# A change to a kernel

A Trainium2 kernel in Tile for eight cores. Each change is traced through the code before it is run; then its result is given, and at the end why.

## The inputs

From the reference program:

~~~python
kernel_name = 'mk_seq_postln_d1_jaxref_r8_99d7b2'
~~~

The reference program's inputs, by name, type and shape, before any split over the cores:

~~~text
L0_attn_x: bfloat16 [32, 256, 128]
L0_attn_qkv_w: bfloat16 [384, 128]
L0_attn_qkv_b: bfloat16 [384]
L0_attn_proj_w: bfloat16 [128, 128]
L0_attn_proj_b: bfloat16 [128]
L0_ffn_ln1_w: bfloat16 [128]
L0_ffn_c_attn_w: bfloat16 [128, 384]
L0_ffn_c_proj_w: bfloat16 [128, 128]
L0_ffn_ln2_w: bfloat16 [128]
L0_ffn_router_w: bfloat16 [128, 8]
L0_ffn_w1: bfloat16 [128, 2048]
L0_ffn_w2: bfloat16 [2048, 128]
~~~

## The kernel

This version passes the check below.

~~~python
import math
import numpy as np
import ml_dtypes
from concourse import mybir
import concourse.bass as bass
BF = mybir.dt.bfloat16
F16 = mybir.dt.float16
F32 = mybir.dt.float32
U32 = mybir.dt.uint32
ALU = mybir.AluOpType
ACTF = mybir.ActivationFunctionType
AX = mybir.AxisListType
NB = 4
SC = 1.0 / math.sqrt(8.0)
EPS = 1e-5
RL_MIN, RL_MAX = 1e-30, 1e30
def input_shard_spec():
    return {"L0_attn_x": (("core_a", "core_b", "hbm"), None, None)}
def _consts():
    bf = ml_dtypes.bfloat16
    c = {}
    perm = np.zeros((128, 256), np.float32)
    perm[:, :128] = np.eye(128)
    for i in range(64):
        perm[2 * i + 1, 128 + 2 * i] = -1.0
        perm[2 * i, 128 + 2 * i + 1] = 1.0
    pos = np.arange(256, dtype=np.float64)
    inv = 1.0 / 10000.0 ** (np.arange(0, 8, 2) / 8.0)
    ang = pos[:, None] * inv[None, :]
    cos = np.repeat(np.cos(ang), 2, axis=1)
    sin = np.repeat(np.sin(ang), 2, axis=1)
    cs = np.stack([cos[:, ::1], sin[:, ::1]], 1).reshape(2, 128, 16).transpose(1, 0, 2).reshape(128, 32)
    r = np.arange(128)
    mk = np.zeros((128, 6), np.float32)
    for j in range(2):
        mk[:, j] = (r // 16) % 2 == j
    for j in range(4):
        mk[:, 2 + j] = (r // 8) % 4 == j
    hm = np.zeros((128, 8, 8), np.float32)
    for h in range(8):
        hm[h * 16 : h * 16 + 8, h, :] = 1.0
    iota = np.tile(np.arange(8, dtype=np.float32), (128, 1))
    c["cf"] = np.concatenate([cs, mk, hm.reshape(128, 64), iota], 1).astype(np.float32)
    tri = (r[None, :] >= r[:, None]).astype(np.float32)
    pool = np.zeros((128, 8), np.float32)
    pool[r, r % 8] = 1.0
    ones0 = np.zeros((128, 128), np.float32)
    ones0[0] = 1.0
    c["cb"] = np.concatenate([np.eye(128, dtype=np.float32), perm, ones0], 1).astype(bf)
    c["cb2"] = np.concatenate([np.tile(tri, (1, 4)), pool], 1).astype(bf)
    il = np.zeros((128, 2, 2, 128), np.float16)
    for t in range(2):
        for s in range(2):
            for p in range(128):
                q = 2 * p + s - 128 * t
                if 0 <= q < 128:
                    il[q, t, s, p] = 1.0
    c["ch"] = np.concatenate([np.eye(128, dtype=np.float16), il.reshape(128, 512)], 1)
    return c
def kernel(tc, ins, outs):
    nc = tc.nc
    out = outs[0]
    ins = {k: v[tuple(slice(None) for _ in v.shape)] for k, v in ins.items()}
    x = ins["L0_attn_x"]
    cst = {k: nc.inline_tensor(v, name="c_" + k) for k, v in _consts().items()}
    V, S, G, T, SY = nc.vector, nc.scalar, nc.gpsimd, nc.tensor, nc.sync
    with (
        tc.sbuf_pool(name="const", bufs=1) as cp,
        tc.sbuf_pool(name="pers", bufs=1) as pp,
        tc.sbuf_pool(name="work", bufs=3) as wp,
        tc.sbuf_pool(name="ptile", bufs=7) as ptp,
        tc.sbuf_pool(name="hpool", bufs=6) as hp,
        tc.psum_pool(name="psS", bufs=2) as psS,
        tc.psum_pool(name="psA", bufs=1) as psA,
        tc.psum_pool(name="psM", bufs=2) as psM,
        tc.psum_pool(name="psZ", bufs=1) as psZ,
    ):
        def load(name, ap, shape, dt, eng=SY):
            t = cp.tile(shape, dt, name=name)
            eng.dma_start(out=t[:], in_=ap)
            return t
        xs = pp.tile([128, 8, 128], BF, name="xs")
        xr = x.rearrange("b (t p) c -> p b t c", p=128)
        xsv = xs[:].rearrange("p (b t) c -> p b t c", t=2)
        SY.dma_start(out=xsv[:, 0], in_=xr[:, 0])
        cb = load("cb", cst["cb"][:, :], [128, 512], BF, S)
        qkvw = cp.tile([128, 3, 128], BF, name="qkvw")
        SY.dma_start(out=qkvw[:], in_=ins["L0_attn_qkv_w"].rearrange("(k p) c -> p k c", p=128))
        braw = cp.tile([1, 512], BF, name="braw")
        qkvb = ins["L0_attn_qkv_b"]
        S.dma_start(out=braw[:, 0:384], in_=qkvb.unsqueeze(0))
        cf = load("cf", cst["cf"][:, :], [128, 110], F32, S)
        ch = load("ch", cst["ch"][:, :], [128, 640], F16)
        cb2 = load("cb2", cst["cb2"][:, :], [128, 520], BF)
        SY.dma_start(out=xsv[:, 1:4], in_=xr[:, 1:4])
        ident, perm, ones0 = cb[:, 0:128], cb[:, 128:384], cb[:, 384:512]
        ident16, ilv = ch[:, 0:128], ch[:, 128:640].rearrange("p (t s q) -> p t s q", t=2, s=2)
        csv, mk, hm, iota8 = cf[:, 0:32].rearrange("p (t k d) -> p t k d", t=2, k=2), cf[:, 32:38], cf[:, 38:102], cf[:, 102:110]
        tri, pool8 = cb2[:, 0:512], cb2[:, 512:520]
        bvcol = cp.tile([128, 1], BF, name="bvcol")
        SY.dma_start(out=bvcol[:], in_=qkvb[256:384].unsqueeze(1))
        pw = cp.tile([128, 128], BF, name="pw")
        SY.dma_start(out=pw[:], in_=ins["L0_attn_proj_w"][:, :])
        pbraw = cp.tile([1, 128], BF, name="pbraw")
        SY.dma_start(out=pbraw[:], in_=ins["L0_attn_proj_b"].unsqueeze(0))
        lnw = cp.tile([128, 2], BF, name="lnw")
        SY.dma_start(out=lnw[:, 0:1], in_=ins["L0_ffn_ln1_w"].unsqueeze(1))
        SY.dma_start(out=lnw[:, 1:2], in_=ins["L0_ffn_ln2_w"].unsqueeze(1))
        caw = cp.tile([128, 384], BF, name="caw")
        SY.dma_start(out=caw[:], in_=ins["L0_ffn_c_attn_w"][:, :])
        cpw = cp.tile([128, 128], BF, name="cpw")
        SY.dma_start(out=cpw[:], in_=ins["L0_ffn_c_proj_w"][:, :])
        rtw = cp.tile([128, 8], BF, name="rtw")
        SY.dma_start(out=rtw[:], in_=ins["L0_ffn_router_w"][:, :])
        w1 = cp.tile([128, 2048], BF, name="w1")
        SY.dma_start(out=w1[:], in_=ins["L0_ffn_w1"][:, :])
        w2 = cp.tile([128, 16, 128], BF, name="w2")
        SY.dma_start(out=w2[:], in_=ins["L0_ffn_w2"].rearrange("(k p) c -> p k c", p=128))
        lnwf = cp.tile([128, 2], F32, name="lnwf")
        mhalf = cp.tile([128, 2], F32, name="mhalf")
        econ = cp.tile([128, 2], F32, name="econ")
        caws = cp.tile([128, 384], F16, name="caws")
        w1s = cp.tile([128, 2048], F16, name="w1s")
        rtws = cp.tile([128, 8], F16, name="rtws")
        sh1 = cp.tile([128, 1], F32, name="sh1")
        sh2 = cp.tile([128, 1], F32, name="sh2")
        brow = cp.tile([128, 512], BF, name="brow")
        va = []
        for i in range(8):
            t = pp.tile([128, 2, 16, 9], F16, name=f"va{i}")
            va.append(t)
        rl_all = pp.tile([128, 8, 32], F32, name="rl_all")
        xT = pp.tile([128, 8, 128], BF, name="xT")
        wcat = cp.tile([128, 512], BF, name="wcat")
        wv = cp.tile([128, 128], BF, name="wv")
        pwT = cp.tile([128, 128], F16, name="pwT")
        prow = cp.tile([128, 128], F16, name="prow")
        qka = [pp.tile([128, 2, 32, 16], F16, name=f"qka{i}") for i in range(2)]
        kwa = [pp.tile([128, 2, 16, 16], F16, name=f"kwa{i}") for i in range(2)]
        cna = [pp.tile([128, 2, 16, 16], F16, name=f"cna{i}") for i in range(2)]
        kq1 = [pp.tile([128, 2, 4, 256], F16, name=f"kq1{i}") for i in range(3)]
        kq2 = [pp.tile([128, 4, 256], F16, name=f"kq2{i}") for i in range(4)]
        qms = [pp.tile([128, 2, 2, 256], F16, name=f"qm{i}") for i in range(3)]
        qm2s = [pp.tile([128, 4, 256], F16, name=f"qm2{i}") for i in range(3)]
        x1s = [pp.tile([128, 2, 128], F16, name=f"x1{i}") for i in range(4)]
        xn1T = [pp.tile([128, 2, 128], F16, name=f"xn1T{i}") for i in range(4)]
        xn2T = [pp.tile([128, 2, 128], F16, name=f"xn2T{i}") for i in range(4)]
        z2s = [pp.tile([128, 2, 128], F16, name=f"z2{i}") for i in range(4)]
        gates = [pp.tile([128, 8, 2], F32, name=f"gt{i}") for i in range(4)]
        fins = [pp.tile([128, 258 if i == 2 else 256], BF, name=f"fin{i}") for i in range(4)]
        everys = [pp.tile([128, 8, 258 if i == 2 else 256], BF, name=f"every{i}") for i in range(4)]
        avs, zps = {}, {}
        sh0 = cp.tile([128, 1], F32, name="sh0")
        cmask = cp.tile([128, 128], F32, name="cmask")
        sel = cp.tile([128, 16, 128], BF, name="sel")
        onec = cp.tile([128, 1], BF, name="onec")
        def qka_init(i, eng):
            eng.memset(qka[i][:], 0.0)
            eng.memset(qka[i][:, :, 16:32, 8:9], 1.0)
        def rstd(dst, var, n):
            e = wp.tile([128, n], F32, name="rse")
            G.tensor_scalar(out=e[:], in0=var, scalar1=EPS, scalar2=1.0, op0=ALU.add, op1=ALU.mult)
            G.tensor_tensor(out=dst, in0=e[:], in1=mhalf[:, 0:n], op=ALU.pow)
        def prep_late():
            G.memset(prow[:], 0.0)
            G.tensor_copy(out=lnwf[:], in_=lnw[:])
            pt = psM.tile([128, 128], BF, name="m")
            T.transpose(pt[:], pw[:], ident)
            V.tensor_copy(out=pwT[:], in_=pt[:])
            yield
            pt = psM.tile([1, 128], F32, name="m")
            T.matmul(pt[:], lhsT=bvcol[:], rhs=pwT[:], start=True, stop=True)
            V.tensor_tensor(out=prow[0:1, :], in0=pt[:], in1=pbraw[:], op=ALU.add)
            G.tensor_scalar(out=caws[:], in0=caw[:], scalar1=lnwf[:, 0:1], scalar2=1.0, op0=ALU.mult, op1=ALU.mult)
            yield
        def prep_moe():
            G.tensor_scalar(out=rtws[:], in0=rtw[:], scalar1=lnwf[:, 1:2], scalar2=1.0, op0=ALU.mult, op1=ALU.mult)
            for k in range(8):
                G.tensor_scalar(out=w1s[:, 256 * k : 256 * k + 256], in0=w1[:, 256 * k : 256 * k + 256],
                                scalar1=lnwf[:, 1:2], scalar2=1.0, op0=ALU.mult, op1=ALU.mult)
                yield
        def zero(eng, *aps):
            for ap in aps:
                eng.memset(ap, 0.0)
                yield
        def stageA1(b, exact=False):
            qk, kw, cn, kq, vb = qka[b % 2], kwa[b % 2], cna[b % 2], kq1[b % 3], va[b]
            E = V if b == 0 else G
            copy = S.copy if b < 2 else V.tensor_copy
            pt = psM.tile([128, 2, 128], BF, name="m")
            for t in range(2):
                T.transpose(pt[:, t, :], xs[:, 2 * b + t, :], ident)
            V.tensor_copy(out=xT[:, 2 * b : 2 * b + 2, :], in_=pt[:])
            if b == 0:
                pt = psM.tile([128, 512], F32, name="m")
                for k in range(2):
                    T.matmul(pt[:, 256 * k : 256 * k + 256], lhsT=qkvw[:, k, :], rhs=perm, start=True, stop=True)
                for k in range(2):
                    (V.tensor_copy if k == 0 else S.copy)(
                        out=wcat[:].rearrange("p (s k c) -> p k s c", s=2, k=2)[:, k],
                        in_=pt[:].rearrange("p (k s c) -> p k s c", s=2, k=2)[:, k],
                    )
            yield
            for t in range(2):
                ps = psM.tile([128, 512], F32, name="m")
                T.matmul(ps[:], lhsT=xT[:, 2 * b + t, :], rhs=wcat[:], start=True, stop=False)
                T.matmul(ps[:], lhsT=ones0, rhs=brow[:], start=False, stop=True)
                t1 = wp.tile([128, 32, 8], F32, name="t1")
                t2 = wp.tile([128, 32, 8], F32, name="t2")
                for k, tk in enumerate((t1, t2)):
                    V.tensor_tensor(
                        out=tk[:], in0=ps[:, 256 * k : 256 * k + 256].rearrange("p (h d) -> p h d", d=8),
                        in1=csv[:, t, k, :].unsqueeze(1).to_broadcast([128, 32, 8]), op=ALU.mult)
                E.tensor_tensor(out=qk[:, t, :, 0:8], in0=t1[:], in1=t2[:], op=ALU.add)
                if b > 0:
                    yield
            if b == 0:
                pt = psZ.tile([128, 128], BF, name="z")
                T.transpose(pt[:], qkvw[:, 2, :], ident)
                S.copy(out=wv[:], in_=pt[:])
            kk = qk[:, :, 16:32, 0:8]
            sq = wp.tile([128, 2, 16, 8], F32, name="sq")
            E.tensor_tensor(out=sq[:], in0=kk, in1=kk, op=ALU.mult)
            if b > 0:
                yield
            if b > 1:
                yield
            ps = psM.tile([128, 4, 256], F16, name="m")
            for t in range(2):
                for k in range(4):
                    T.transpose(
                        ps[:, k, 128 * t : 128 * t + 128],
                        qk[:, t, 8 * k : 8 * k + 8, :].rearrange("p h e -> p (h e)"), ident16)
            qkT = wp.tile([128, 4, 256], F16, name="qkT")
            copy(out=qkT[:], in_=ps[:])
            if not exact:
                n1 = wp.tile([128, 32], F32, name="n1")
                n2 = wp.tile([128, 32], F32, name="n2")
                n3 = wp.tile([128, 32], F32, name="n3")
                if b > 1:
                    yield
                V.tensor_reduce(out=n1[:], in_=sq[:].rearrange("p t h d -> p (t h) d"), axis=AX.X, op=ALU.add)
                V.tensor_tensor(out=n2[:], in0=n1[:], in1=n1[:], op=ALU.mult)
                V.tensor_scalar(out=n3[:], in0=n2[:], scalar1=40000.0, scalar2=None, op0=ALU.add)
                V.reciprocal(out=n3[:], in_=n3[:])
                V.tensor_tensor(out=n2[:], in0=n2[:], in1=n3[:], op=ALU.mult)
                for t in range(2):
                    E.tensor_tensor(
                        out=kw[:, t, :, 0:8], in0=qk[:, t, 16:32, 0:8],
                        in1=n2[:, 16 * t : 16 * t + 16].unsqueeze(2).to_broadcast([128, 16, 8]), op=ALU.mult)
            for g in range(4):
                (S.copy if b == 0 else V.tensor_copy)(
                    out=kq[32 * g : 32 * g + 32, :, g, :], in_=qkT[32 * g : 32 * g + 32, 2:4, :])
            qc = qkT[:, 0:2, :]
            if not exact:
                yield
                if b > 0:
                    yield
                ps = psM.tile([128, 2, 8], F32, name="m")
                for u in range(2):
                    for t in range(2):
                        T.matmul(ps[:, u, :], lhsT=kw[:, t, 8 * u : 8 * u + 8, :].rearrange("p h e -> p (h e)"),
                                 rhs=pool8, start=(t == 0), stop=(t == 1))
                kg = wp.tile([128, 2, 8, 8], F16, name="kg")
                for u in range(2):
                    V.tensor_tensor(
                        out=kg[:, u, :, :], in0=ps[:, u, :].unsqueeze(1).to_broadcast([128, 8, 8]),
                        in1=hm.rearrange("p (h g) -> p h g", g=8), op=ALU.mult)
                if b > 0:
                    yield
                ps = psM.tile([128, 2, 2, 64], F32, name="m")
                for t in range(2):
                    for u in range(2):
                        T.matmul(ps[:, t, u, :], lhsT=qkT[:, u, 128 * t : 128 * t + 128],
                                 rhs=kg[:, u, :, :].rearrange("p h g -> p (h g)"), start=True, stop=True)
                V.tensor_reduce(
                    out=cn[:, :, :, 8], in_=ps[:].rearrange("p t u (h g) -> p t (u h) g", g=8),
                    axis=AX.X, op=ALU.max, negate=True)
                if b > 0:
                    yield
                ps = psM.tile([128, 2, 256], F16, name="m")
                for t in range(2):
                    for u in range(2):
                        T.transpose(ps[:, u, 128 * t : 128 * t + 128],
                                    cn[:, t, 8 * u : 8 * u + 8, :].rearrange("p h e -> p (h e)"), ident16)
                qct = wp.tile([128, 2, 256], F16, name="qc")
                V.tensor_tensor(out=qct[:], in0=ps[:], in1=qkT[:, 0:2, :], op=ALU.add)
                qc = qct[:]
            for j in range(2):
                V.tensor_scalar(out=qms[b % 3][:, :, j, :], in0=qc, scalar1=mk[:, j : j + 1], scalar2=None, op0=ALU.mult)
            if b > 1:
                yield
            ps = psM.tile([128, 2, 128], F32, name="m")
            for t in range(2):
                T.matmul(ps[:, t, :], lhsT=xT[:, 2 * b + t, :], rhs=wv[:], start=True, stop=True)
            copy(out=vb[:, :, :, 0:8], in_=ps[:].rearrange("p t (h d) -> p t h d", d=8))
            yield
        def add_shift(dst, h, ex, q0, last):
            for k, part in enumerate(ex):
                rhs = part[:, q0:256]
                if len(dst.shape) == 3:
                    rhs = rhs.rearrange("p (t q) -> p t q", t=2)
                T.matmul(dst, lhsT=sel[:, h, :], rhs=rhs, start=False, stop=last and k == 1)
        def row_max(b, causal):
            nm = wp.tile([128, 2, 16], F32, name="nm", bufs=1)
            for t in range(2):
                for c in range(4):
                    ps = psS.tile([128, 4, 256], F32, name="s")
                    for e in range(4):
                        if causal:
                            T.matmul(ps[:, e, :], lhsT=qm2s[b % 3][:, e, 128 * t : 128 * t + 128], rhs=kq2[b][:, c, :],
                                     start=True, stop=True)
                        else:
                            u, g, j = c // 2, 2 * (c % 2) + e // 2, e % 2
                            T.matmul(ps[:, e, :], lhsT=qms[b % 3][:, u, j, 128 * t : 128 * t + 128],
                                     rhs=kq1[b % 3][:, u, g, :], start=True, stop=True)
                    src, n = ps, 256
                    if causal:
                        src, n = wp.tile([128, 4, 256], F32, name="cs4", bufs=1), 128 * (t + 1)
                        if t:
                            V.tensor_copy(out=src[:, :, 0:128], in_=ps[:, :, 0:128])
                        V.tensor_tensor(out=src[:, :, 128 * t : n], in0=ps[:, :, 128 * t : n],
                                        in1=cmask[:].unsqueeze(1).to_broadcast([128, 4, 128]), op=ALU.add)
                    V.tensor_reduce(out=nm[:, t, 4 * c : 4 * c + 4], in_=src[:, :, 0:n], axis=AX.X, op=ALU.max, negate=True)
            hi = wp.tile([128, 2, 128], BF, name="nmh", bufs=1)
            lo = wp.tile([128, 2, 128], BF, name="nml", bufs=1)
            G.memset(hi[:], 0.0)
            G.memset(lo[:], 0.0)
            V.tensor_copy(out=hi[:, :, 0:16], in_=nm[:])
            V.tensor_tensor(out=lo[:, :, 0:16], in0=nm[:], in1=hi[:, :, 0:16], op=ALU.subtract)
            parts = []
            for k, src in enumerate((hi, lo)):
                ps = psM.tile([128, 2, 128], BF, name="m")
                for t in range(2):
                    T.transpose(ps[:, t, :], src[:, t, :], ident)
                d = wp.tile([128, 256], BF, name=f"nmT{k}", bufs=1)
                V.tensor_copy(out=d[:], in_=ps[:].rearrange("p t q -> p (t q)"))
                parts.append(d)
            return parts
        def exact_pass():
            G.memset(sh0[:], 0.0)
            G.memset(cmask[:], 0.0)
            G.affine_select(out=cmask[:], in_=cmask[:], pattern=[[-1, 128]], compare_op=ALU.is_ge, fill=-1e30,
                            base=0, channel_multiplier=1)
            for h in range(16):
                V.tensor_copy(out=sel[:, h, :], in_=ident[:, h : h + 1].to_broadcast([128, 128]))
            for b in range(NB):
                for _ in stageA1(b, exact=True):
                    pass
                ex = row_max(b, False)
                for i in range(8):
                    iterB1(b, i, ex)()
                for _ in stageC1(b):
                    pass
                ex = row_max(b, True)
                for i in range(8):
                    later, mask = iterB2(b, i, ex)
                    mask()
                    later()
                for _ in stageC2(b):
                    pass
                for q in range(4):
                    for f in iterD(b, q):
                        f()
                for _ in stageE(b):
                    pass
            for b in range(NB):
                store(b)
        def check_range():
            ok = wp.tile([128, 2, 256], F32, name="ok", bufs=1)
            rl = rl_all[:].rearrange("p s h -> p (s h)")
            G.tensor_scalar(out=ok[:, 0], in0=rl, scalar1=RL_MIN, scalar2=1.0, op0=ALU.is_gt, op1=ALU.mult)
            G.tensor_scalar(out=ok[:, 1], in0=rl, scalar1=RL_MAX, scalar2=1.0, op0=ALU.is_lt, op1=ALU.mult)
            yield
            yield
            V.tensor_reduce(out=fins[2][:, 256:257], in_=ok[:].rearrange("p a f -> p (a f)"), axis=AX.X, op=ALU.min)
            G.tensor_copy(out=fins[2][:, 257:258], in_=fins[2][:, 256:257])
            yield
        def newav(b):
            avs[b] = psA.tile([128, 2, 16, 9], F32, name="av")
        def iterB1(b, i, ex=None):
            u, g = i // 4, i % 4
            s = psS.tile([128, 2, 512], F32, name="s")
            for kb in range(2):
                T.matmul(s[:, kb, :], lhsT=kq1[b % 3][:, u, g, 128 * kb : 128 * kb + 128],
                         rhs=qms[b % 3][:, u, :, :].rearrange("p j q -> p (j q)"), start=True, stop=ex is None)
                for j in range(2 if ex else 0):
                    add_shift(s[:, kb, 256 * j : 256 * j + 256], 8 * u + 2 * g + j, ex, 0, j == 1)
            p = ptp.tile([128, 2, 2, 256], BF, name="p")
            S.activation(out=p[:].rearrange("p k j q -> p (k j q)"), in_=s[:].rearrange("p k q -> p (k q)"),
                         func=ACTF.Exp, bias=sh0[:, 0:1] if ex else sh1[:, 0:1], scale=SC)
            def later():
                if i == 0:
                    newav(b)
                av = avs[b]
                for j in range(2):
                    h = 8 * u + 2 * g + j
                    for qb in range(2):
                        for kb in range(2):
                            T.matmul(av[:, qb, h, :], lhsT=p[:, kb, j, 128 * qb : 128 * qb + 128],
                                     rhs=va[b][:, kb, h, :], start=(kb == 0), stop=(kb == 1))
            return later
        def iterB2(b, i, ex=None):
            g, jp = i // 2, i % 2
            vv, kq = va[4 + b], kq2[b]
            s = psS.tile([128, 1024], F32, name="s")
            q2 = qm2s[b % 3][:, 2 * jp : 2 * jp + 2, :]
            T.matmul(s[:, 0:512].rearrange("p (t j q) -> p t j q", t=2, j=2), lhsT=kq[:, g, 0:128],
                     rhs=q2.rearrange("p j (t q) -> p t j q", t=2), start=True, stop=ex is None)
            for j in range(2 if ex else 0):
                add_shift(s[:, 0:512].rearrange("p (t j q) -> p t j q", t=2, j=2)[:, :, j, :], 4 * g + 2 * jp + j, ex, 0, j == 1)
            T.matmul(s[:, 512:768].rearrange("p (j q) -> p j q", j=2), lhsT=kq[:, g, 128:256],
                     rhs=q2[:, :, 128:256], start=True, stop=ex is None)
            for j in range(2 if ex else 0):
                add_shift(s[:, 512 + 128 * j : 640 + 128 * j], 4 * g + 2 * jp + j, ex, 128, j == 1)
            p = ptp.tile([128, 3, 2, 128], BF, name="p")
            S.activation(out=p[:].rearrange("p a j q -> p (a j q)"), in_=s[:, 0:768], func=ACTF.Exp, bias=sh0[:, 0:1] if ex else sh2[:, 0:1], scale=SC)
            def mask():
                if jp == 0:
                    V.tensor_tensor(
                        out=p[:, 0:3:2, :, :].rearrange("p a j q -> p a (j q)"),
                        in0=p[:, 0:3:2, :, :].rearrange("p a j q -> p a (j q)"),
                        in1=tri.rearrange("p (a f) -> p a f", a=2), op=ALU.mult)
                else:
                    for a in (0, 2):
                        G.affine_select(
                            out=p[:, a, :, :], in_=p[:, a, :, :], pattern=[[0, 2], [1, 128]],
                            compare_op=ALU.is_ge, fill=0.0, base=0, channel_multiplier=-1)
            def later():
                if i == 0:
                    newav(4 + b)
                av = avs[4 + b]
                for j in range(2):
                    h = 4 * g + 2 * jp + j
                    T.matmul(av[:, 0, h, :], lhsT=p[:, 0, j, :], rhs=vv[:, 0, h, :], start=True, stop=True)
                    T.matmul(av[:, 1, h, :], lhsT=p[:, 1, j, :], rhs=vv[:, 0, h, :], start=True, stop=False)
                    T.matmul(av[:, 1, h, :], lhsT=p[:, 2, j, :], rhs=vv[:, 1, h, :], start=False, stop=True)
            return later, mask
        def iterD(b, q):
            xf = xn2T[b][:].rearrange("p t q -> p (t q)")
            s = psS.tile([128, 4, 256], F32, name="s")
            for f in range(4):
                T.matmul(s[:, f, :], lhsT=w1s[:, 128 * (4 * q + f) : 128 * (4 * q + f) + 128], rhs=xf, start=True, stop=True)
            h = hp.tile([128, 4, 256], F16, name="h")
            S.activation(out=h[:].rearrange("p f q -> p (f q)"), in_=s[:].rearrange("p f q -> p (f q)"), func=ACTF.Gelu)
            pr = hp.tile([128, 2, 2, 128], F16, name="pr")
            def later():
                ps = psM.tile([128, 2, 2, 128], F32, name="m")
                for e in range(2):
                    for t in range(2):
                        for f in range(2):
                            T.matmul(ps[:, e, t, :], lhsT=h[:, 2 * e + f, t:256:2],
                                     rhs=w2[:, 4 * q + 2 * e + f, :], start=(f == 0), stop=(f == 1))
                V.tensor_tensor(out=pr[:], in0=ps[:],
                                in1=gates[b][:, 2 * q : 2 * q + 2, :].unsqueeze(3).to_broadcast([128, 2, 2, 128]), op=ALU.mult)
                G.tensor_tensor(out=pr[:, 0], in0=pr[:, 0], in1=pr[:, 1], op=ALU.add)
            def last():
                if q == 0:
                    z = psZ.tile([128, 2, 128], F32, name="z") if b % 2 == 1 else psA.tile([128, 2, 128], F32, name="av")
                    zps[b] = z
                    for s2 in range(2):
                        for t in range(2):
                            T.matmul(z[:, s2, :], lhsT=ilv[:, t, s2, :], rhs=z2s[b][:, t, :], start=(t == 0 and s2 == 0), stop=False)
                z = zps[b]
                T.matmul(z[:].rearrange("p t c -> p (t c)"), lhsT=ident16, rhs=pr[:, 0].rearrange("p t c -> p (t c)"),
                         start=False, stop=(q == 3))
            return later, last
        def attn_norm(av, slot, yT):
            rl = rl_all[:, slot, :].rearrange("p (t h) -> p t h", t=2)
            V.reciprocal(out=rl, in_=av[:, :, :, 8])
            y = wp.tile([128, 2, 128], F16, name="y")
            V.tensor_tensor(
                out=y[:].rearrange("p t (h d) -> p (t h) d", d=8),
                in0=av[:].rearrange("p t h d -> p (t h) d")[:, :, 0:8],
                in1=rl_all[:, slot, :].unsqueeze(2).to_broadcast([128, 32, 8]), op=ALU.mult)
            yield
            ps = psM.tile([128, 2, 128], F16, name="m")
            for t in range(2):
                T.transpose(ps[:, t, :], y[:, t, :], ident16)
            V.tensor_copy(out=yT[:], in_=ps[:])
            yield
        def stats(src):
            st = wp.tile([128, 2, 6], F32, name="st")
            mv = wp.tile([128, 2, 2], F32, name="mv")
            for t in range(2):
                V.bn_stats(out=st[:, t, :], in_=src[:, t, :])
            for t in range(2):
                V.bn_aggr(out=mv[:, t, :], in_=st[:, t, :])
            r = wp.tile([128, 2], F32, name="r")
            rstd(r[:], mv[:, :, 1], 2)
            return mv, r
        def norm(dst, src, mv, r):
            for t in range(2):
                V.tensor_scalar(out=dst[:, t, :], in0=src[:, t, :], scalar1=mv[:, t, 0:1], scalar2=r[:, t : t + 1],
                                op0=ALU.subtract, op1=ALU.mult)
        def stageC1(b):
            yT = wp.tile([128, 2, 128], F16, name="yT")
            yield from attn_norm(avs[b], 2 * b, yT)
            z = psZ.tile([128, 2, 128], F32, name="z")
            for t in range(2):
                T.matmul(z[:, t, :], lhsT=yT[:, t, :], rhs=pwT[:], start=True, stop=False)
                T.matmul(z[:, t, :], lhsT=ident, rhs=xs[:, 2 * b + t, :], start=False, stop=False)
                T.matmul(z[:, t, :], lhsT=ones0, rhs=prow[:], start=False, stop=True)
            mv, r = stats(z)
            yield
            v2 = wp.tile([128, 2], F32, name="v2")
            G.tensor_tensor(out=v2[:], in0=r[:], in1=r[:], op=ALU.mult)
            G.tensor_scalar(out=v2[:], in0=v2[:], scalar1=-EPS, scalar2=1.0 + EPS, op0=ALU.mult, op1=ALU.add)
            yield
            r2 = wp.tile([128, 2], F32, name="r2")
            G.tensor_tensor(out=r2[:], in0=v2[:], in1=mhalf[:], op=ALU.pow)
            yield
            x1 = x1s[b]
            norm(x1, z, mv, r)
            xn = wp.tile([128, 2, 128], F16, name="xn")
            yield
            yield
            for t in range(2):
                V.tensor_scalar(out=xn[:, t, :], in0=x1[:, t, :], scalar1=r2[:, t : t + 1], scalar2=None, op0=ALU.mult)
            yield
            ps = psM.tile([128, 2, 128], F16, name="m")
            for t in range(2):
                T.transpose(ps[:, t, :], xn[:, t, :], ident16)
            xt = xn1T[b]
            V.tensor_copy(out=xt[:], in_=ps[:])
            yield
            xf = xt[:].rearrange("p t q -> p (t q)")
            ps = psM.tile([128, 2, 256], F32, name="m")
            for k in range(2):
                T.matmul(ps[:, k, :], lhsT=caws[:, 128 * k : 128 * k + 128], rhs=xf, start=True, stop=True)
            qk2 = wp.tile([128, 2, 256], F16, name="qk2")
            V.tensor_copy(out=qk2[:], in_=ps[:])
            for g in range(4):
                V.tensor_copy(out=kq2[b][32 * g : 32 * g + 32, g, :], in_=qk2[32 * g : 32 * g + 32, 1, :])
            for j in range(4):
                V.tensor_scalar(out=qm2s[b % 3][:, j, :], in0=qk2[:, 0, :], scalar1=mk[:, 2 + j : 3 + j], scalar2=None, op0=ALU.mult)
            yield
            ps = psM.tile([128, 2, 128], F32, name="m")
            for t in range(2):
                T.matmul(ps[:, t, :], lhsT=xt[:, t, :], rhs=caws[:, 256:384], start=True, stop=True)
            V.tensor_copy(out=va[4 + b][:, :, :, 0:8], in_=ps[:].rearrange("p t (h d) -> p t h d", d=8))
            yield
        def stageC2(b):
            yT = wp.tile([128, 2, 128], F16, name="yT")
            yield from attn_norm(avs[4 + b], 2 * b + 1, yT)
            z = psZ.tile([128, 2, 128], F32, name="z")
            for t in range(2):
                T.matmul(z[:, t, :], lhsT=yT[:, t, :], rhs=cpw[:], start=True, stop=False)
                T.matmul(z[:, t, :], lhsT=ident16, rhs=x1s[b][:, t, :], start=False, stop=True)
            mv, r = stats(z)
            V.tensor_tensor(out=z2s[b][:], in0=z[:], in1=x1s[b][:], op=ALU.add)
            yield
            yield
            yield
            xn = wp.tile([128, 2, 128], F16, name="xn")
            norm(xn, z, mv, r)
            yield
            ps = psM.tile([128, 2, 128], F16, name="m")
            for t in range(2):
                T.transpose(ps[:, t, :], xn[:, t, :], ident16)
            xt = xn2T[b]
            V.tensor_copy(out=xt[:], in_=ps[:])
            yield
            ps = psM.tile([128, 2, 8], F32, name="m")
            for t in range(2):
                T.matmul(ps[:, t, :], lhsT=xt[:].rearrange("p t q -> p (t q)")[:, t:256:2], rhs=rtws[:], start=True, stop=True)
            lg = wp.tile([128, 2, 8], F32, name="lg")
            V.tensor_copy(out=lg[:], in_=ps[:])
            mx = wp.tile([128, 2, 8], F32, name="mx")
            ix = wp.tile([128, 2, 8], U32, name="ix")
            for t in range(2):
                V.max(out=mx[:, t, :], in_=lg[:, t, :])
            d = wp.tile([128, 2], F32, name="gd")
            V.tensor_tensor(out=d[:], in0=mx[:, :, 1], in1=mx[:, :, 0], op=ALU.subtract)
            e2 = wp.tile([128, 2], F32, name="ge")
            G.tensor_tensor(out=e2[:], in0=econ[:], in1=d[:], op=ALU.pow)
            for t in range(2):
                V.max_index(out=ix[:, t, :], in_max=mx[:, t, :], in_values=lg[:, t, :])
            ixf = wp.tile([128, 2, 2], F32, name="ixf")
            V.tensor_copy(out=ixf[:], in_=ix[:, :, 0:2])
            yield
            if b < 3:
                yield
            g = wp.tile([128, 2, 2], F32, name="gg")
            g1 = wp.tile([128, 2], F32, name="g1")
            V.tensor_scalar(out=g1[:], in0=e2[:], scalar1=1.0, scalar2=None, op0=ALU.add)
            V.reciprocal(out=g[:, :, 0], in_=g1[:])
            V.tensor_tensor(out=g[:, :, 1], in0=e2[:], in1=g[:, :, 0], op=ALU.mult)
            gt = gates[b]
            gb = wp.tile([128, 8, 2], F32, name="gb")
            for t in range(2):
                G.tensor_scalar(out=gt[:, :, t], in0=iota8, scalar1=ixf[:, t, 0:1], scalar2=g[:, t, 0:1], op0=ALU.is_equal, op1=ALU.mult)
                G.tensor_scalar(out=gb[:, :, t], in0=iota8, scalar1=ixf[:, t, 1:2], scalar2=g[:, t, 1:2], op0=ALU.is_equal, op1=ALU.mult)
            G.tensor_tensor(out=gt[:], in0=gt[:], in1=gb[:], op=ALU.add)
            yield
        def stageE(b):
            mv, r = stats(zps[b])
            yield
            yield
            norm(fins[b][:, 0:256].rearrange("p (t c) -> p t c", t=2), zps[b], mv, r)
            yield
            send(b)
            yield
        def send(b):
            every, fin = everys[b], fins[b]
            with tc.collective(replica_groups=[list(range(8))], shared_outs=[every[:]], sems=1) as cc:
                (recv,) = cc.sems
                cc.remote_dma_broadcast_einops(
                    every[:], fin[:], remote_sem=recv, repeat="R p f -> S p R f")
                cc.wait_inc(recv, 16, acquire=[every[:]])
        def store(b):
            ov = out[:, :, :].rearrange("(r b) (p t) c -> b p r (t c)", b=NB, t=2)
            SY.dma_start(out=ov[b, :, 0:4], in_=everys[b][:, 0:4, 0:256])
            SY.dma_start(out=ov[b, :, 4:8], in_=everys[b][:, 4:8, 0:256])
        ET = mybir.EngineType
        with tc.manual_schedule(engines={ET.PE, ET.Activation, ET.DVE, ET.Pool}):
            G.memset(brow[:], 0.0)
            qka_init(0, V)
            G.memset(kwa[0][:], 0.0)
            G.memset(cna[0][:], 0.0)
            V.memset(kq1[0][:], 0.0)
            G.memset(sh1[:], -25.0)
            G.memset(sh2[:], -20.0)
            G.memset(mhalf[:], -0.5)
            G.memset(econ[:], math.e)
            G.memset(onec[:], 1.0)
            for i in range(4):
                G.memset(va[i][:, :, :, 8:9], 1.0)
            S.copy(out=brow[0:1, 0:256], in_=braw[:, 0:256])
            S.mul(out=brow[0:1, 256:512:2], in_=braw[:, 1:256:2], mul=-1.0)
            S.copy(out=brow[0:1, 257:512:2], in_=braw[:, 0:256:2])
            qka_init(1, G)
            G.memset(kwa[1][:], 0.0)
            G.memset(cna[1][:], 0.0)
            a0, a1 = stageA1(0), stageA1(1)
            next(a0)
            next(a0)
            G.memset(kq1[1][:], 0.0)
            for _ in a0:
                next(a1, None)
            stream = [("B1", b, i) for b in range(4) for i in range(8)]
            stream += [("B2", b, i) for b in range(4) for i in range(8)]
            stream += [("D", b, i) for b in range(4) for i in range(4)]
            starts = {}
            def begin(at, gen, then=0):
                starts.setdefault(at, []).append((gen, then))
            begin(0, a1)
            begin(0, zero(G, kq1[2][:]))
            begin(0, prep_late())
            begin(1, stageA1(2))
            begin(6, prep_moe())
            begin(12, stageA1(3))
            begin(14, zero(G, *(kq2[i][:] for i in range(4))))
            for b in range(4):
                begin(8 * b + 10 + (b > 2), stageC1(b), (19, 26, 32, 37)[b])
                begin(43 + 8 * b + (b < 3), stageC2(b))
                begin(64 + 4 * b + 9, stageE(b))
            for i in range(4, 8):
                G.memset(va[i][:, :, :, 8:9], 1.0)
            begin(70, check_range())
            due, active = {}, []
            it = 0
            while it < len(stream) or active or any(k >= it for k in due) or any(k >= it for k in starts):
                if it < len(stream):
                    kind, b, i = stream[it]
                    if kind == "D":
                        l1, l2 = iterD(b, i)
                        due.setdefault(it + 2, []).append(l1)
                        due.setdefault(it + 5, []).append(l2)
                    else:
                        if kind == "B1":
                            l, lag = iterB1(b, i), 2
                        else:
                            (l, m), lag = iterB2(b, i), 4
                            due.setdefault(it + 1, []).append(m)
                        due.setdefault(it + lag + (i == 0), []).append(l)
                for f in due.pop(it, []):
                    f()
                new = starts.pop(it, [])
                for a in new + [a for a in active if it >= a[1]]:
                    if next(a[0], "end") == "end":
                        if a in active:
                            active.remove(a)
                    elif a in new:
                        active.append(a)
                it += 1
            okr = wp.tile([128, 1], F32, name="okr", bufs=1)
            okb = wp.tile([128, 1], BF, name="okb", bufs=1)
            flag = wp.tile([1, 1], mybir.dt.int32, name="flag", bufs=1)
            V.tensor_reduce(out=okr[:], in_=everys[2][:, :, 256], axis=AX.X, op=ALU.min)
            V.tensor_copy(out=okb[:], in_=okr[:])
            ps = psM.tile([1, 1], F32, name="m")
            T.matmul(ps[:], lhsT=okb[:], rhs=onec[:], start=True, stop=True)
            V.tensor_scalar(out=flag[:], in0=ps[:], scalar1=127.5, scalar2=None, op0=ALU.is_lt)
        for b in range(NB):
            store(b)
        redo = nc.values_load(flag[0:1, 0:1], min_val=0, max_val=1)
        with tc.If(redo > 0, preferred_fallthrough_block=False):
            exact_pass()
~~~

## The check

Each version is built for the chip and then run in the instruction-level simulator with its race detector on. The run must end, and the outputs must be finite and agree with the reference within bounds. A version can fail by a data race, a semaphore race, a deadlock, NaN or inf, wrong values, a read of memory that it has not written, or a refusal by the build. The simulator fills memory that was never written with NaN and refuses most reads of bytes that still belong to an earlier tile. Tile gives a tile its slot at its first write; tiles of one tag take their slots in the order in which the code first writes them, while other ready work may be reordered; a deadlock over slots is found when the kernel is built.

## Change 1, to the kernel above

~~~diff
--- before.py
+++ after.py
@@ -266,8 +266,7 @@
                     V.tensor_tensor(
                         out=kg[:, u, :, :], in0=ps[:, u, :].unsqueeze(1).to_broadcast([128, 8, 8]),
                         in1=hm.rearrange("p (h g) -> p h g", g=8), op=ALU.mult)
-                if b > 0:
-                    yield
+                yield
                 ps = psM.tile([128, 2, 2, 64], F32, name="m")
                 for t in range(2):
                     for u in range(2):
@@ -276,8 +275,7 @@
                 V.tensor_reduce(
                     out=cn[:, :, :, 8], in_=ps[:].rearrange("p t u (h g) -> p t (u h) g", g=8),
                     axis=AX.X, op=ALU.max, negate=True)
-                if b > 0:
-                    yield
+                yield
                 ps = psM.tile([128, 2, 256], F16, name="m")
                 for t in range(2):
                     for u in range(2):
@@ -453,7 +451,8 @@
                                      rhs=w2[:, 4 * q + 2 * e + f, :], start=(f == 0), stop=(f == 1))
                 V.tensor_tensor(out=pr[:], in0=ps[:],
                                 in1=gates[b][:, 2 * q : 2 * q + 2, :].unsqueeze(3).to_broadcast([128, 2, 2, 128]), op=ALU.mult)
-                G.tensor_tensor(out=pr[:, 0], in0=pr[:, 0], in1=pr[:, 1], op=ALU.add)
+                if b < 3:
+                    G.tensor_tensor(out=pr[:, 0], in0=pr[:, 0], in1=pr[:, 1], op=ALU.add)
             def last():
                 if q == 0:
                     z = psZ.tile([128, 2, 128], F32, name="z") if b % 2 == 1 else psA.tile([128, 2, 128], F32, name="av")
@@ -462,8 +461,10 @@
                         for t in range(2):
                             T.matmul(z[:, s2, :], lhsT=ilv[:, t, s2, :], rhs=z2s[b][:, t, :], start=(t == 0 and s2 == 0), stop=False)
                 z = zps[b]
-                T.matmul(z[:].rearrange("p t c -> p (t c)"), lhsT=ident16, rhs=pr[:, 0].rearrange("p t c -> p (t c)"),
-                         start=False, stop=(q == 3))
+                n = 1 if b < 3 else 2
+                for e in range(n):
+                    T.matmul(z[:].rearrange("p t c -> p (t c)"), lhsT=ident16, rhs=pr[:, e].rearrange("p t c -> p (t c)"),
+                             start=False, stop=(q == 3 and e == n - 1))
             return later, last
         def attn_norm(av, slot, yT):
             rl = rl_all[:, slot, :].rearrange("p (t h) -> p t h", t=2)
@@ -597,6 +598,8 @@
             mv, r = stats(zps[b])
             yield
             yield
+            if b == 0:
+                yield
             norm(fins[b][:, 0:256].rearrange("p (t c) -> p t c", t=2), zps[b], mv, r)
             yield
             send(b)
@@ -637,7 +640,7 @@
             next(a0)
             G.memset(kq1[1][:], 0.0)
             for _ in a0:
-                next(a1, None)
+                next(a1)
             stream = [("B1", b, i) for b in range(4) for i in range(8)]
             stream += [("B2", b, i) for b in range(4) for i in range(8)]
             stream += [("D", b, i) for b in range(4) for i in range(4)]
@@ -647,14 +650,14 @@
             begin(0, a1)
             begin(0, zero(G, kq1[2][:]))
             begin(0, prep_late())
-            begin(1, stageA1(2))
+            begin(3, stageA1(2))
             begin(6, prep_moe())
             begin(12, stageA1(3))
             begin(14, zero(G, *(kq2[i][:] for i in range(4))))
             for b in range(4):
                 begin(8 * b + 10 + (b > 2), stageC1(b), (19, 26, 32, 37)[b])
                 begin(43 + 8 * b + (b < 3), stageC2(b))
-                begin(64 + 4 * b + 9, stageE(b))
+                begin(64 + 4 * b + (9 if b < 3 else 7), stageE(b))
             for i in range(4, 8):
                 G.memset(va[i][:, :, :, 8:9], 1.0)
             begin(70, check_range())
@@ -666,7 +669,7 @@
                     if kind == "D":
                         l1, l2 = iterD(b, i)
                         due.setdefault(it + 2, []).append(l1)
-                        due.setdefault(it + 5, []).append(l2)
+                        due.setdefault(it + (5 if b < 3 else 4 if it < 78 else 3), []).append(l2)
                     else:
                         if kind == "B1":
                             l, lag = iterB1(b, i), 2
~~~

### Trace

1. The diff, hunk by hunk.
 - `stageA1`: two `if b > 0: yield` become plain `yield`, so only b == 0 changes. They sit after the `kg` block and after the `cn` reduce, both inside `if not exact`.
 - `iterD.later`: the Pool add of `pr[:, 0]` and `pr[:, 1]` runs only for b < 3.
 - `iterD.last`: for b == 3, two matmuls (e = 0, 1) into z, with `stop` on e == n - 1 of q == 3.
 - `stageE`: one more yield for b == 0, before `norm`.
 - The prologue: `next(a1, None)` becomes `next(a1)`.
 - `begin(3, stageA1(2))`, formerly 1; stageE(3) begins at 83, formerly 85.
 - The due trip of `l2` for b == 3 becomes it + 4 or it + 3, formerly it + 5.

2. Prologue trips. The yields of `stageA1(0)` are now: after `wcat`; at `if not exact: yield` after the `kq` copies; after `kg`; after the `cn` reduce; at the end. Two `next(a0)` use the first two, so the `for _ in a0` body runs three times. `a1` yields after `xT`, twice in the t loop, after `sq`, after `kq`, once more, after `kg`, after `cn`, and at the end: nine. Three `next(a1)` consume three of them, so no StopIteration leaves the call.

3. Do the three early segments of `a1` read something not yet written? Segment 1 reads `xs` and `ident`, which DMAs fill. Segments 2 and 3 read `wcat`, written in a0's first segment, and `brow`, written by `G.memset(brow[:], 0.0)` and three ScalarE lines before a0. They write `qka[1]`, set by `qka_init(1, G)` earlier. `G.memset(kq1[1][:], 0.0)` still precedes the loop, while `kq1[1]` data is written in segment 5. All bytes have a writer first.

4. Can interleaving a0 and a1 jam `psM` (two slots)? Within a0 segment 3, `ps` is written by TensorE and read by the `kg` multiply before the yield. Segment 4 reads its `ps` in the `cn` reduce, and segment 5 in `qct` and the copy to `vb`. Each a1 segment likewise reads what it allocated: `xT` copy, then the `t1`/`t2` multiplies. No `psM` tile stays open across a yield, so a later first write waits only for reads already earlier in every queue. `qkT` and `kg` of a0 stay open across yields, but their tags have three slots and a1 allocates its own only in segments 5 and 7, after a0 has ended.

5. `a1` in the loop: trip 0 runs segment 4, trip 1 segment 5 (`kq1[1]`), trip 5 segment 9 (`qms[1]`, `va[1]`). B1 for b = 1 starts at trip 8. It is ready.

6. `stageA1(2)` starting at 3: is it late? Its yields number twelve: the nine of b = 1 plus three `if b > 1`. Segment k runs at trip k + 2. `kq1[2]` is written in segment 7 at trip 9, `qms[2]` in segment 11 at trip 13, `va[2]` in segment 12 at trip 14. B1 for b = 2 reads at trip 16, and its first `later` is at 19. The zeroing of `kq1[2]` is at trip 0. `stageA1(2)` overlaps `stageA1(3)`, which starts at 12, for trips 12 to 14. The two use different `qka`, `kwa`, `cna`, `qms` and `kq1` indices, and `qkT` of b = 3 comes at trip 17. In time, with no shared buffer crossed.

7. The due trips of `last` for b = 3. The D trips are 76 to 79. `l1` is due at 78, 79, 80, 81. `l2`: 76 + 4 = 80, 77 + 4 = 81, 78 + 3 = 81, 79 + 3 = 82. Does any `last` run before its `later`? q0: 78 then 80; q1: 79 then 81; q2: 80 then 81; q3: 81 then 82. In `due[81]` the q1 entry was appended at trip 77 and q2 at 78, so the order is q0, q1, q2, q3. The matmul that opens the group comes first and the one with `stop` comes last.

8. Accumulation. The q0 call issues `start=(t == 0 and s2 == 0)` once. The Trainium skill's PSUM page says that such a matmul clears the bits of the whole bank over the quadrants written; the others then overwrite clear columns and add on set ones. The new loop adds `pr[:, 0]` and `pr[:, 1]` with `start=False`, giving the same sum as the dropped Pool add, rounded once less. The operand `pr[:, e]` is 256 contiguous F16 columns in SBUF beside F16 `ident16`, and the output is 256 fp32 columns, 1 KiB of one bank. For b < 3, n = 1 restores the old matmul and stop. Both halves of `pr` are written by the VectorE multiply.

9. Does the earlier z of b = 3 collide with the sole `psZ` slot? That slot holds the z of b = 1. stageE(1) begins at 77: stats at 77, an empty step at 78, `norm` at 79. The first write for b = 3 is at 80. Every reader of the old tile is ahead in order, so TensorE waits on a VectorE line that depends on nothing later. A margin of one trip, but sufficient.

10. Does the extra yield of stageE(0) hold `psA` too long? stageE(0): stats at 73, steps at 74 and 75, `norm` at 76. The z of b = 2 in `psA` is first written at 72 + 5 = 77, and `due` runs before generators, yet 76 is a full trip earlier. No cycle.

11. stageE(3) at 83: the last write to `zps[3]` is at 82, so stats reads a complete sum. At 83 the new generator runs before the active one, so the stats of E(3) precede the norm of E(2). The tags `st`, `mv` and `r` have three slots; E(3) takes the slot of E(0), whose last read was at 76. Sends fall at 77, 80, 84 and 86, in order of b as before. `check_range` writes column 256 of `fins[2]` at 72, before 84.

12. `hp` has six slots. `pr` of an iteration is first written two trips after it, and the tile six iterations back was read at most five trips after its own, one trip before that write trip. Shortening the lag only helps. In `exact_pass`, `later` then `last` still run in that order.

13. Weighing: no place leads to a failure. The riskiest new access is the first write of z for b = 3 into the single `psZ` slot at trip 80, closed by `norm(fins[b]...)` of stageE(1) at trip 79. The forecast is a pass.

Verdict before the run: it passes the check (chance of passing: 94 in 100).

### Result

The version passed the check.

## Why change 1 passed

A near version deadlocked:

~~~text
concourse.bass_interp.DeadlockException: Deadlock detected!
Tile z_2208 (needed by I-2209, InstMatmult from kernel.py::462) is waiting for a slot of tag 'z' (without tag= or offset=, a tile's tag is its name) of pool 'psZ' (bufs=1); all of that tag's slots are held by z_2008.
If the tiles on a line above must be live at the same time, raise bufs= for their tag or give some of them another tag.
Core 0, ins I-2210, InstMatmult from kernel.py::462 deadlocked waiting for instruction I-2209, InstMatmult from kernel.py::462 to start in instruction I-2210
[cut]
~~~

From that version to this one:

~~~diff
--- before.py
+++ after.py
@@ -599,5 +599,5 @@
             yield
             yield
-            if b < 2:
+            if b == 0:
                 yield
             norm(fins[b][:, 0:256].rearrange("p (t c) -> p t c", t=2), zps[b], mv, r)
~~~

The riskiest place is the single `psZ` slot of tag `z`. The z of b = 1 keeps it until `norm(fins[b]...)` in stageE(1) has read it; the z of b = 3 needs it at its first matmul in `last`, q == 0. That call is due at 76 + 4 = 80. stageE(1) begins at 64 + 4 + 9 = 77, so stats is at 77, an empty step at 78 and `norm` at 79. The release is therefore queued before the need.

The near version's `if b < 2:` moves that `norm` to trip 80. Within a trip, `for f in due.pop(it, [])` runs before the generators, so the matmul is emitted first. Also in `due[80]` is the `later` of q == 2, whose VectorE multiply needs matmuls queued behind the waiting one, and `norm` is queued behind that multiply: a cycle under `manual_schedule`. The message gives the tag, `bufs=1` and z_2208 waiting for z_2008; its line 462 is the `ilv` matmul in `last`, which writes tag `z` of `psZ` only for odd b, and the two versions differ only for b == 1, so these are the z of b = 3 and of b = 1.

The rule, from the message and the code: in a hand-ordered schedule with a one-slot tag, a tile's first write waits until the old tile's last use has run, so that use must not be queued behind work that needs the write. `if b == 0:` leaves the `norm` of stageE(1) at 79.

The trace in hindsight. Step 9 decided it: norm of stageE(1) at 79, first write of the b = 3 tile at 80, margin one trip, which the near version removes. Step 12 is false in "one trip before that write trip": a `pr` written at k + 2 replaces the tile of iteration k - 6, last read by k - 6 + 5 = k - 1, three trips earlier. The conclusion of that step stands. The other trip counts recompute as stated. The pass settles the slot doubts of steps 4, 9, 10 and 12; the chip is not run.

To carry over. When yields or due trips change in a hand-ordered schedule with a one-slot PSUM tag, compute the trip of the old tile's last reader and of the new tile's first write, and within one trip check which kind of work is emitted first.
